# A change to a kernel

A Trainium2 kernel in raw Bass. Each change is traced through the code before it is run; then its result is given, and at the end why.

## The inputs

From the reference program:

~~~python
kernel_name = 'mk_adaln_d1_jaxref_r4_0fc955'
~~~

The reference program's inputs, by name, type and shape:

~~~text
L0_attn_x: float32 [2, 2048, 256]
L0_attn_ln_w: float32 [256]
L0_attn_ln_b: float32 [256]
L0_attn_f_W_in: float32 [1024, 256]
L0_attn_f_W_conv: float32 [512, 4]
L0_attn_f_b_conv: float32 [512]
L0_attn_f_W_x: float32 [48, 512]
L0_attn_f_W_dt: float32 [512, 16]
L0_attn_f_b_dt: float32 [512]
L0_attn_f_A_log: float32 [512, 16]
L0_attn_f_D: float32 [512]
L0_attn_f_W_out: float32 [256, 512]
L0_attn_b_W_in: float32 [1024, 256]
L0_attn_b_W_conv: float32 [512, 4]
L0_attn_b_b_conv: float32 [512]
L0_attn_b_W_x: float32 [48, 512]
L0_attn_b_W_dt: float32 [512, 16]
L0_attn_b_b_dt: float32 [512]
L0_attn_b_A_log: float32 [512, 16]
L0_attn_b_D: float32 [512]
L0_attn_b_W_out: float32 [256, 512]
L0_ffn_gate_w: float32 [8, 256]
L0_ffn_w1: float32 [8, 256, 256]
L0_ffn_b1: float32 [8, 256]
L0_ffn_w2: float32 [8, 256, 256]
L0_ffn_b2: float32 [8, 256]
L0_ffn_w3: float32 [8, 256, 256]
L0_ffn_b3: float32 [8, 256]
L0_ffn_sw1: float32 [512, 256]
L0_ffn_sw2: float32 [512, 256]
L0_ffn_sw3: float32 [256, 512]
L0_c: float32 [2, 256]
L0_wmod: float32 [256, 1536]
~~~

## The kernel

This version passes the check below. Parts that the changes do not touch are left out, as marked.

~~~python
from contextlib import ExitStack
import concourse.bass as bass
from concourse import mybir
ALU = mybir.AluOpType
ACT = mybir.ActivationFunctionType
AX_X = mybir.AxisListType.X
F32 = mybir.dt.float32
U32 = mybir.dt.uint32
I32 = mybir.dt.int32
P = 128
BATCH, SEQ, DM = 2, 2048, 256
DI = 2 * DM
# ... lines 13 to 16 left out
TB = 512
NBLK = BATCH * SEQ // TB
# ... lines 19 to 21 left out
NC = DI // P
GN = 4
NG = DS // GN
CH = P // GN
UNITS = NC * GN
STEPS = 2 * NBLK
ALL_UNITS = STEPS * UNITS
# ... lines 29 to 42 left out
ORDER = [0, 3, 1, 2, 4, 7, 5, 6]
X_LOADS = [0, 1, 2, 2, 3, 3, 3, 3]
LAST = NBLK - 1
ROUTE = 8
S_G, S_U, S_O = (3, 5), (4, 6), (7, 4)
F_CONST = 15
TAKEN = [n for n in range(NBLK) if n not in (SEG, NBLK - 1)] + [NBLK - 1, SEG]
XP_AT = [(15, 0), (15, 2), (3, 0), (3, 2)]
CONV_AT = [(2, 1), (2, 2), (5, 1), (6, 0)]
OUT_AT = [(4, 1), (5, 0)]
# ... lines 53 to 74 stand in the diff
BANK_USE = bank_uses()
MOD_ORDER = [(0, 0), (1, 0), (0, 1), (0, 2), (1, 1), (1, 2)]
# ... lines 77 to 87 stand in the diff
    return sum(keeps_state(u) for u in range(U + 1))
def mixer_and_experts(nc, A, out):
    with ExitStack() as top:
        sem = lambda name: top.enter_context(nc.semaphore(name))
        dram = lambda name, shape: nc.dram_tensor(name, shape, F32, kind="Internal").ap()
        xnT_dram = dram("xnT_scratch", (NBLK, P, KD * TB))
        t_dram = dram("t_scratch", (NBLK, P, NT * DM))
        bc_dram = dram("bc_scratch", (2, 2, 1, NG, GN, TB))
        dt_dram = dram("dt_scratch", (2, NC, GN, CH, TB))
        dtu_dram = dram("dtu_scratch", (2, CH, TB))
# ... lines 98 to 101 left out
        psum = top.enter_context(nc.psum_tensor("psum", [P, 8, TB], F32))
# ... lines 103 to 105 left out
        keep = lambda name, shape, dt=F32: top.enter_context(nc.sbuf_tensor(name, shape, dt))
        ident = keep("ident", [P, P])
        mix = ExitStack()
        sb2 = lambda name, shape, dt=F32: mix.enter_context(nc.sbuf_tensor(name, shape, dt))
# ... lines 110 to 121 left out
        neg_a = sb2("neg_a", [P, 2, UNITS, NG])
# ... lines 123 to 130 left out
        state = sb2("state", [P, 2, UNITS, NG, 1])
        sp_tmp = sb2("sp_tmp", [P, NC, TB])
        t_blk = sp_tmp[:, 0:2, :].rearrange("p a b -> p (a b)")
        x_dbl = sp_tmp[0:48, NC - 1, :]
        dt = sb2("dt", [P, NC, TB])
        dtu = dt
        with_decays = nc.sbuf_base
        dt_rep = sb2("dt_rep", [P, 2, GN, TB])
        dtu_rep = sb2("dtu_rep", [P, 1, TB])
# ... lines 140 to 170 left out
        before = sb3("before", [P, P])
# ... lines 172 to 240 left out
        part = lambda at, n, m: flat[:, at * DM:(at + n * m) * DM].rearrange("p (n d) -> p n d", n=n)
        hx = part(0, 4, 2)
        yt = part(8, 4, 1)
        xtT = part(12, 2, 1)
        hs = part(14, 2, 1)
        hsT = part(16, 2, 1)
        xt = flat[:, 18 * DM:18 * DM + 4 * ROW].rearrange("p (n d) -> p n d", n=4)
        row_gate = part(24, 2, 1)
# ... lines 249 to 279 left out
        xnT_full = sem("xnT_full")
        xnT_copied = sem("xnT_copied")
        xnT_stored = [sem("xnT_stored0"), sem("xnT_stored1")]
        xnT_loaded = [sem("xnT_loaded0"), sem("xnT_loaded1")]
        taps_loaded = [sem("taps_loaded0"), sem("taps_loaded1")]
        bank_full = [sem("bank_full0"), sem("bank_full1")]
        bank_free = [sem("bank_free0"), sem("bank_free1")]
        xp_ready = sem("xp_ready")
# ... lines 288 to 299 stand in the diff
        dtu_loaded = sem("dtu_loaded")
        xc_done = sem("xc_done")
        sz_done = sem("sz_done")
        pool_mult_done = sem("pool_mult_done")
        vector_mult_done = sem("vector_mult_done")
        exp_done = sem("exp_done")
        scan_done = sem("scan_done")
        prod_done = sem("prod_done")
# ... lines 308 to 376 left out
        def take_bank(pe, kind, q, index):
            n = BANK_USE[kind, q, index]
            if n >= 2:
                pe.wait_ge(bank_free[n % 2], n // 2)
            return PS_P + n % 2, bank_full[n % 2]
        def filled(eng, kind, q, index):
            n = BANK_USE[kind, q, index]
            eng.wait_ge(bank_full[n % 2], n // 2 + 1)
            return PS_P + n % 2, bank_free[n % 2]
        def drained(eng, kind, q, index):
            n = BANK_USE[kind, q, index]
            eng.wait_ge(bank_free[n % 2], n // 2 + 1)
        def turn_bank(n, kd):
            return PS_Y if n == LAST else 2 * ((n - 1) % 2) + kd
        def mult_ready(eng, U):
            if on_pool(U):
                eng.wait_ge(pool_mult_done, pool_mults(U))
# ... lines 394 to 398 left out
        def b_ready(eng, U):
            eng.wait_ge(b_loaded, 16 * GN * (U // UNITS + 1))
# ... lines 401 to 413 left out
        def _(sp):
# ... lines 415 to 439 left out
            def load_xnT(q):
# ... lines 441 to 443 left out
                filled(sp, "z", q - 2, 3)
                sp.dma_start(xnT[:, q % 2].rearrange("p k t -> p (k t)"), xnT_dram[block_of(q)]
                             ).then_inc(xnT_loaded[q % 2], 16)
            def load_taps(q, c):
                if NC * q + c >= 2:
                    filled(sp, "conv", *divmod(NC * q + c - 2, NC))
                sp.dma_start(taps[:, c % 2].rearrange("p t m -> p (t m)"), taps_dram[NC * (q % 2) + c]
                             ).then_inc(taps_loaded[c % 2], 16)
            def spread_rows(q):
                drained(sp, "xdbl", q, 0)
                if q >= 2:
                    sp.wait_ge(b_loaded, 16 * GN * (q - 1))
                    sp.wait_ge(c_loaded, 16 * GN * (q - 1))
# ... lines 457 to 460 left out
                if q >= 2:
                    last = UNITS * (q - 1) - 1
                    mult_ready(sp, last)
                    mult_ready(sp, last - 1)
                    sp.wait_ge(prod_done, last + 1)
                for wide, is_c, loaded in ((b_rep, 0, b_loaded), (c_rep, 1, c_loaded)):
                    for a in range(GN):
                        sp.dma_start(wide[q % 2][a * CH:(a + 1) * CH, :, :],
# ... lines 469 to 503 stand in the diff
                    drained(sp, "out", q, b)
                sp.dma_start(t_dram[block_of(q)], t_blk).then_inc(t_stored, 16)
            for k in range(6):
                load_taps(*divmod(k, NC))
            spread_rows(0)
            store_dt(0, 0)
# ... lines 510 to 531 stand in the diff
                spread_dt(q, 3)
                if q + 2 < STEPS:
# ... lines 534 to 545 stand in the diff
            sp.wait_ge(prod_done, UNITS * (STEPS - 1))
            sp.wait_ge(chunk_summed, NC * (STEPS - 1))
            sp.wait_ge(mod_stored, 16)
            for dst, name in ((gate, "gate"), (fmod, None)):
                sp.dma_start(dst[:], mod_dram if name is None else A[name]).then_inc(f_gate_loaded, 16)
            def load_block(p):
                n = TAKEN[p]
                if p >= 2:
# ... lines 554 to 569 left out
            store_sum(STEPS - 1)
            sp.wait_ge(t_stored, 16 * STEPS)
# ... lines 572 to 612 left out
        def _(pool):
            nc.gpsimd.memset(ident[:], 0.0).then_inc(consts, 1)
# ... lines 615 to 617 left out
            nc.gpsimd.affine_select(out=ident[:], in_=ident[:], compare_op=ALU.not_equal, fill=1.0,
                                    base=0, pattern=[[-1, P]], channel_multiplier=1).then_inc(consts, 1)
            nc.gpsimd.memset(no_halo[:], 0.0).then_inc(zeroed, 1)
            for n, away in enumerate(range(-P + CH, P, CH)):
# ... lines 622 to 624 left out
            def power(n, ln):
                part = slice(ORDER[n] * NT, (ORDER[n] + 1) * NT)
                pool.wait_ge(p1_var, 2 * n + ln + 1)
                nc.gpsimd.tensor_tensor(rstd[:, ln, part], rstd[:, ln, part], minus_half[:], ALU.pow
# ... lines 629 to 632 left out
            for D in range(2):
                if D == 1:
                    power(0, 0)
                for c in range(NC):
                    nc.gpsimd.tensor_tensor(
                        taps_out[:, NC * D + c], ident[:].rearrange("p (a m) -> p a m", a=1).broadcast_to((P, TAPS, P)),
                        w_conv[:, D, c, :].rearrange("p (t a) -> p t a", a=1).broadcast_to((P, TAPS, P)),
                        ALU.mult).then_inc(taps_built, 1)
            power(0, 1)
# ... lines 642 to 653 stand in the diff
                pool.wait_ge(dtu_loaded, 16 * GN * n)
                b_ready(pool, U)
                dbu_free(pool, U)
                nc.gpsimd.tensor_tensor(dbu[:, U % DBU, :, :], dtu_rep[:].broadcast_to((P, NG, TB)),
                                        b_rep[U // UNITS % 2][:], ALU.mult).then_inc(pool_mult_done, 1)
            def weigh(U):
                q = U // UNITS
                if U % UNITS == 0:
                    pool.wait_ge(c_loaded, 16 * GN * (q + 1))
# ... lines 663 to 694 left out
                    pool.wait_ge(f_count, 5)
                    nc.gpsimd.tensor_copy(tile_no[:], count_i[:]).then_inc(f_const, 1)
                    nc.gpsimd.tensor_copy(token_no[:], token_i[:]).then_inc(f_const, 1)
                    nc.gpsimd.tensor_copy(landed[:], landed_i[:].rearrange("p a b -> p (a b)")).then_inc(f_const, 1)
                if t == 9:
                    nc.gpsimd.tensor_copy(trash_no[:], trash_i[:]).then_inc(f_const, 1)
                    nc.gpsimd.tensor_copy(region[:], region_i[:]).then_inc(f_const, 1)
                    nc.gpsimd.tensor_copy(carry[:], region_i[:]).then_inc(f_const, 1)
# ... lines 703 to 737 stand in the diff
            for p in range(2):
                norm_power(p)
            def scatter(p, k):
                n, m = TAKEN[p], 2 * p + k
                pool.wait_ge(a_slots, m + 1)
                pool.wait_ge(scaled, (NT + 2) * (m + 1))
                for tt in range(NT):
                    nc.gpsimd.indirect_dma_start(
# ... lines 746 to 761 left out
            def tiles(s, r):
# ... lines 763 to 773 left out
                nc.gpsimd.indirect_dma_start(
                    out, bass.IndirectOffsetOnAxis(ap=target_u[:, r:r + 1], axis=0), yt[:, r % 4, :], None,
                    compute_op=ALU.add).then_inc(y_stored[r % 4], 16)
            tile_loop(pool, tiles)
        @block.scalar
        def _(act):
# ... lines 780 to 787 left out
            for b, j, parts in ((0, 0, (0, 1)), (1, 0, (0, 1)), (0, 1, (None,)), (0, 2, (1, 0)), (1, 1, (None,)),
                                (1, 2, (1, 0))):
                act.wait_ge(mod_full, mod_order(b, j) + 1)
                for n, add in enumerate(parts):
# ... lines 792 to 794 left out
                    if add:
                        nc.scalar.activation(out_, in_, ACT.Identity, bias=1.0).then_inc(mod_copied, 1)
                    else:
                        nc.scalar.activation(out_, in_, ACT.Copy).then_inc(mod_copied, 1)
# ... lines 799 to 801 left out
            for D in range(2):
                for c in range(NC):
                    nc.scalar.activation(diag_d[:, D, c, :], ident[:], ACT.Copy, scale=d_skip[:, D, c:c + 1]
                                         ).then_inc(diag_done, 1)
            act.wait_ge(neg_a_done, 1)
            nc.scalar.activation(neg_a[:], neg_a[:], ACT.Copy, scale=-1.0).then_inc(neg_a_done, 1)
            act.wait_ge(ln_loaded, 32)
            def copy_turned(n, kd):
                act.wait_ge(xnT_full, KD * n + kd + 1)
                if n == 0:
                    bank, free = filled(act, "turn", 0, kd)
                else:
                    bank, free = turn_bank(n, kd), None
# ... lines 815 to 817 left out
                nc.scalar.activation(dst, psum[:, bank, :], ACT.Identity, scale=ln_w[:, kd:kd + 1],
                                     bias=ln_b[:, kd:kd + 1]).then_inc(xnT_copied, 1)
                if n == 0:
                    act.wait_ge(xnT_copied, kd + 1)
                    act.sem_inc(free, 1)
# ... lines 823 to 834 left out
            def copy_xp(q, c):
                k = NC * q + c
                D = q % 2
                before, body, after = ((slice(0, HALO), slice(HALO, HALO + TB), slice(TB - HALO, TB)) if D == 0 else
                                       (slice(TB, TB + HALO), slice(0, TB), slice(0, HALO)))
                if k >= 2:
                    filled(act, "conv", *divmod(k - 2, NC))
                if q // 2 % SEG == 0:
                    nc.scalar.activation(xp[:, c % 2, before], no_halo[:], ACT.Copy).then_inc(xp_ready, 1)
                else:
                    act.wait_ge(xp_ready, 3 * (k - 2 * NC + 1))
                    nc.scalar.activation(xp[:, c % 2, before], halo[:, D, c, :], ACT.Copy).then_inc(xp_ready, 1)
                bank, free = filled(act, "x", q, c)
                nc.scalar.activation(xp[:, c % 2, body], psum[:, bank, :], ACT.Copy).then_inc(xp_ready, 1)
                act.wait_ge(xp_ready, 3 * k + 2)
                nc.scalar.activation(halo[:, D, c, :], xp[:, c % 2, body][:, after], ACT.Copy).then_inc(xp_ready, 1)
                act.sem_inc(free, 1)
            def copy_z(q, c):
                if c == 0 and q > 0:
                    filled(act, "out", q - 1, 1)
# ... lines 855 to 857 left out
                bank, free = filled(act, "z", q, c)
                nc.scalar.activation(sz[:, c, :], psum[:, bank, :], ACT.Copy).then_inc(free, 1)
            def copy_out(q, b):
                bank, free = filled(act, "out", q, b)
                nc.scalar.activation(t_blk[:, b * TB:(b + 1) * TB], psum[:, bank, :], ACT.Copy).then_inc(free, 1)
            def silu_z(q):
                for c in (NC - 2, NC - 1):
                    drained(act, "z", q, c)
                nc.scalar.activation(sz[:], sz[:], ACT.Silu).then_inc(sz_done, 1)
                nc.scalar.preload_act_table_set(EXP_AND_LN)
            def copy_conv(q, c):
                if c == 0 and q >= 2:
                    act.wait_ge(chunk_summed, NC * (q - 1))
                bank, free = filled(act, "conv", q, c)
                nc.scalar.activation(xc[:, q % 2, c, :], psum[:, bank, :], ACT.Identity,
                                     bias=b_conv[:, q % 2, c:c + 1]).then_inc(free, 1)
            def silu_xc(q):
                for c in (NC - 2, NC - 1):
                    drained(act, "conv", q, c)
# ... lines 877 to 889 stand in the diff
                    act.wait_ge(bc_stored, 16 * (q + 1))
                bank, free = filled(act, "dt", q, c)
                nc.scalar.activation(dt[:, c, :], psum[:, bank, :], ACT.Relu,
                                     bias=b_dt[:, q % 2, c:c + 1]).then_inc(sp_relu, 1)
                nc.scalar.activation(sp_tmp[:, c, :], psum[:, bank, :], ACT.Abs,
# ... lines 895 to 905 stand in the diff
                act.wait_ge(scan_done, NG * (U + 1))
                nc.scalar.activation(state[:, q % 2, u, :, :], hst[:, U % RING, :, last:last + 1], ACT.Copy
                                     ).then_inc(state_saved, 1)
            def decay(U, i):
                q, u = divmod(U, UNITS)
                G, j = divmod(U, GN)
                K = NG * U + i
                if j == 0 and i == 0:
                    act.wait_ge(dt_loaded[G % 2], 16 * GN * (G // 2 + 1))
                if K >= 4:
                    act.wait_ge(scan_done, K - 3)
                nc.scalar.activation(psum[:, PS_A + i, :], dt_rep[:, G % 2, j, :], ACT.Exp,
# ... lines 918 to 924 left out
            copy_block(1)
            for c in range(2, NC):
                copy_xp(0, c)
            copy_block(2)
            for c in range(2, NC):
                copy_conv(0, c)
            silu_xc(0)
# ... lines 932 to 941 stand in the diff
            copy_block(5)
            act.wait_ge(w_late, 32)
            nc.scalar.activation(w_out[:], w_out[:], ACT.Copy, scale=0.5).then_inc(w_out_done, 1)
            copy_block(6)
            act.wait_ge(neg_a_done, 2)
            for T in range(ALL_UNITS):
                q, t = divmod(T, UNITS)
                ahead = q + 1 < STEPS
                for n in range(NG):
                    if n == 3 and T > 0 and keeps_state(T - 1):
                        save_state(T - 1)
                    decay(T, n)
                    if T == 0 and n == 3:
                        copy_block(LAST)
                    if q > 0 and (t, n) in OUT_AT:
                        copy_out(q - 1, OUT_AT.index((t, n)))
                    if (t, n) in Z_AT:
                        copy_z(q, Z_AT.index((t, n)))
                    if (t, n) == SILU_Z_AT:
                        silu_z(q)
                    if ahead:
                        if (t, n) in CONV_AT:
                            copy_conv(q + 1, CONV_AT.index((t, n)))
                        if (t, n) == SILU_X_AT:
                            silu_xc(q + 1)
                        if (t, n) in XP_AT[2:]:
                            copy_xp(q + 1, XP_AT.index((t, n)))
                        if (t, n) == XDBL_AT:
# ... lines 970 to 977 stand in the diff
            act.wait_ge(pool_mult_done, pool_mults(ALL_UNITS - 1))
            act.wait_ge(f_const, F_CONST)
            nc.scalar.activation(send[:].rearrange("p m t d -> p (m t d)"),
                                 no_halo[:, 0:1].broadcast_to((P, 4 * NT * ROW)), ACT.Copy).then_inc(trash_set, 1)
            act.wait_ge(trash_set, 1)
            nc.scalar.activation(trash[:, :, DM], trash_no[:], ACT.Copy).then_inc(trash_set, 1)
            def turned(n):
                if n >= 2:
                    act.wait_ge(s_u_full, NC * (n - 1))
                for kd in range(KD):
                    act.wait_ge(t_full[kd], n + 1)
                    nc.scalar.activation(h2T[:, n % 2, kd, :], psum[:, kd, :], ACT.Copy).then_inc(t_free[kd], 1)
# ... lines 990 to 998 left out
            def scale_tokens(p, k):
# ... lines 1000 to 1005 left out
                for tt in range(NT):
                    t = n * NT + tt
                    nc.scalar.activation(send[:, m % 4, tt, 0:DM], h2[:, t, :], ACT.Copy, scale=weight[:, k, t:t + 1]
                                         ).then_inc(scaled, 1)
                nc.scalar.activation(send[:, m % 4, :, DM], token_no[:, rows_of(n)], ACT.Copy).then_inc(scaled, 1)
                nc.scalar.activation(send[:, m % 4, :, DM + 1:ROW],
                                     batch_flag[:, n // SEG:n // SEG + 1, :].broadcast_to((P, NT, BATCH)), ACT.Copy
                                     ).then_inc(scaled, 1)
            copy_out(STEPS - 1, 0)
            for n in range(NBLK):
                turned(n)
                if n == 0:
                    copy_out(STEPS - 1, 1)
# ... lines 1019 to 1030 left out
            def copy_tile(s, r):
# ... lines 1032 to 1034 left out
                nc.scalar.activation(xtT[:, r % 2, :], psum[:, r % 2, 0:DM], ACT.Copy).then_inc(xtT_copied, 1)
# ... lines 1036 to 1040 left out
            def begin_gate(s, r, m):
# ... lines 1042 to 1044 left out
                nc.scalar.activation(row_gate[:, r % 2, :], fmod[:, 0, 3, :], ACT.Copy, scale=xt[:, r % 4, DM + 1:DM + 2]
                                     ).then_inc(gate_begun, 1)
            def copy_hidden(s, r):
# ... lines 1048 to 1050 left out
                nc.scalar.activation(hsT[:, r % 2, :], psum[:, 4 + r % 2, 0:DM], ACT.Copy).then_inc(hsT_copied, 1)
# ... lines 1052 to 1067 left out
        def _(dve):
            def statistics(ln, n):
# ... lines 1070 to 1081 left out
                part = slice(k * NT, (k + 1) * NT)
                nc.vector.tensor_scalar(rstd[:, ln, part], mv[:, ln, part, 1], EPS, None, ALU.add).then_inc(p1_var, 1)
            def modulate(n):
# ... lines 1085 to 1092 left out
                for tt in range(NT):
                    tile = H[:, k * NT + tt, :]
                    dve.wait_ge(p1_scaled, NT * n + tt + 1)
                    nc.vector.scalar_tensor_tensor(tile, tile, rstd[:, 0, k * NT + tt:k * NT + tt + 1], mod[:, b, 0, :],
                                                   ALU.mult, ALU.add).then_inc(h_done, 1)
# ... lines 1098 to 1106 left out
            def bound_gates():
                dve.wait_ge(mod_copied, 10)
                for n, j in enumerate((2, 5)):
# ... lines 1110 to 1116 left out
                    nc.vector.scalar_tensor_tensor(mod[:, :, j, :], mod_sign[:], -1.0, mod_abs[:], ALU.add, ALU.mult
# ... lines 1118 to 1132 left out
            def multiply(U):
# ... lines 1134 to 1136 left out
                nc.vector.tensor_tensor(dbu[:, U % DBU, :, :],
                                        psum[:, PS_U:PS_U + 1, :].broadcast_to((P, NG, TB)),
                                        b_rep[U // UNITS % 2][:], ALU.mult).then_inc(vector_mult_done, 1)
            def scan(U, i):
                q, u = divmod(U, UNITS)
                backward = q % 2 == 1
                if i == 0:
                    mult_ready(dve, U)
                    if U >= RING:
                        dve.wait_ge(chunk_summed, (U - RING) // GN + 1)
                start = 0.0 if q // 2 % SEG == 0 else state[:, q % 2, u, i, :]
                dve.wait_ge(exp_done, NG * U + i + 1)
                nc.vector.tensor_tensor_scan(
                    time_order(hst[:, U % RING, i, :], backward), time_order(psum[:, PS_A + i, :], backward),
                    time_order(dbu[:, U % DBU, i, :], backward), start, ALU.mult, ALU.add).then_inc(scan_done, 1)
            def row(n, j, count):
                return fmod[:, n // SEG, j:j + 1, :].broadcast_to((P, count, DM))
            def norm_statistics(p):
# ... lines 1155 to 1160 left out
                nc.vector.tensor_tensor(block_x1, block_x1, tin[:, half], ALU.add).then_inc(f_x1, 1)
# ... lines 1162 to 1168 left out
                nc.vector.tensor_scalar(fvar[:, half], fmv[:, half, :, 1], EPS, None, ALU.add).then_inc(f_var, 1)
            def norm_apply(p):
# ... lines 1171 to 1176 left out
                for tt in range(NT):
                    t = n * NT + tt
                    dve.wait_ge(f_norm, NT * p + tt + 1)
                    nc.vector.scalar_tensor_tensor(h2[:, t, :], h2[:, t, :], frstd[:, half, tt:tt + 1],
                                                   fmod[:, n // SEG, 1, :], ALU.mult, ALU.add).then_inc(f_h2, 1)
# ... lines 1182 to 1190 left out
            def rank_experts(p):
# ... lines 1192 to 1199 left out
                chain(nc.vector.tensor_reduce(fsum[:], sc, axis=AX_X, op=ALU.add))
# ... lines 1201 to 1210 left out
                chain(nc.vector.tensor_tensor(cmp_gt[:], cmp_gt[:], cmp_eq[:], ALU.add))
                chain(nc.vector.tensor_reduce(rank[:, rows_of(n), :], cmp_gt[:], axis=AX_X, op=ALU.add))
# ... lines 1213 to 1220 left out
            def place_tokens(p):
# ... lines 1222 to 1224 left out
                counted(nc.vector.tensor_tensor(
                    place[:], psum[:, 2, NT * NE:2 * NT * NE].rearrange("p (t e) -> p t e", t=NT),
                    carry[:].rearrange("p (a e) -> p a e", a=1).broadcast_to((P, NT, NE)), ALU.add))
                settle()
                nc.vector.tensor_tensor(carry[:], carry[:], psum[:, 2, 2 * NT * NE:2 * NT * NE + NE], ALU.add
# ... lines 1230 to 1237 left out
                for k in range(2):
                    nc.vector.tensor_reduce(weight[:, k, rows], picked_w[:, k], axis=AX_X, op=ALU.add
                                            ).then_inc(a_weights, 1)
                for k in range(2):
                    counted(nc.vector.tensor_reduce(slot[:, k, rows], picked[:, k], axis=AX_X, op=ALU.add))
# ... lines 1243 to 1252 left out
            def add_shared(j):
                for b in range(2):
# ... lines 1255 to 1263 left out
                    nc.vector.tensor_tensor(half_x1, half_x1, o_tmp[:], ALU.add).then_inc(s_x1, 1)
# ... lines 1265 to 1267 left out
            for T in range(ALL_UNITS):
                q, t = divmod(T, UNITS)
                if T + 1 < ALL_UNITS and not on_pool(T + 1):
                    multiply(T + 1)
                if T == 2:
# ... lines 1273 to 1275 left out
                for i in range(NG):
                    scan(T, i)
# ... lines 1278 to 1287 left out
            dve.wait_ge(scan_done, NG * ALL_UNITS)
            h = hst[:, (ALL_UNITS - 1) % RING, :, :]
            nc.vector.tensor_tensor(h, h, c_rep[(STEPS - 1) % 2][:], ALU.mult).then_inc(prod_done, 1)
# ... lines 1291 to 1294 left out
            gate_y(STEPS - 1, NC - 1)
# ... lines 1296 to 1325 left out
            counted(nc.vector.tensor_reduce(n_tiles[:], cmp_n, axis=AX_X, op=ALU.add))
            settle()
            counted(nc.vector.tensor_tensor(n_before[:], lower[:], across(n_tiles[:], NE), ALU.mult))
            counted(nc.vector.tensor_scalar(jump[:], n_tiles[:], -float(P), float(REGION), ALU.mult, ALU.add))
            settle()
            counted(nc.vector.tensor_reduce(end_tile[:], n_before[:], axis=AX_X, op=ALU.add))
            settle()
            counted(nc.vector.tensor_tensor(end_tile[:], end_tile[:], n_tiles[:], ALU.add))
# ... lines 1334 to 1338 left out
            counted(nc.vector.tensor_reduce(expert[:], cmp_s[:], axis=AX_X, op=ALU.add))
# ... lines 1340 to 1344 left out
            counted(nc.vector.tensor_reduce(first_row[:], jumps[:], axis=AX_X, op=ALU.add))
            settle()
            nc.vector.scalar_tensor_tensor(first_row_u[:], tile_no[:], float(P), first_row[:], ALU.mult, ALU.add
                                           ).then_inc(a_tables, 1)
            nc.vector.scalar_tensor_tensor(follows_u[:, 1:TILES], changes[:, 1:TILES], 16.0, landed[:, 0:TILES - 1],
                                           ALU.mult, ALU.add).then_inc(a_tables, 1)
# ... lines 1351 to 1355 left out
            def bias_hidden(s, r):
# ... lines 1357 to 1360 left out
                nc.vector.tensor_tensor(hx[:, r % 4:r % 4 + 1, :], psum[:, 2 + r % 2:3 + r % 2, :],
                                        b13[:, bass.ds(e, 1), :], ALU.add).then_inc(hx_done, 1)
                nc.vector.tensor_copy(target_u[:, r:r + 1], xt[:, r % 4, DM:DM + 1]).then_inc(target_kept, 1)
            def gate_rows(s, r):
                dve.wait_ge(gate_begun, s + 1)
                nc.vector.scalar_tensor_tensor(row_gate[:, r % 2, :], fmod[:, 1, 3, :], xt[:, r % 4, DM + 2:DM + 3],
                                               row_gate[:, r % 2, :], ALU.mult, ALU.add).then_inc(gate_done, 1)
# ... lines 1368 to 1371 left out
            def bias_result(s, r):
# ... lines 1373 to 1376 left out
                nc.vector.tensor_tensor(yt[:, r % 4:r % 4 + 1, :], psum[:, 6 + r % 2:7 + r % 2, 0:DM],
                                        b2[:, bass.ds(e, 1), :], ALU.add).then_inc(y_biased, 1)
# ... lines 1379 to 1391 left out
        def _(pe):
# ... lines 1393 to 1400 left out
            def turn_xn(n, kd):
                if kd == 0:
                    pe.wait_ge(p1_norm, NT * (n + 1))
                if n == 0:
                    bank = take_bank(pe, "turn", 0, kd)[0]
                else:
                    bank = turn_bank(n, kd)
# ... lines 1408 to 1413 left out
                for tt in range(NT):
                    ins = nc.tensor.transpose(psum[:, bank, tt * P:(tt + 1) * P],
                                              xn[:, n % 3, tt, kd * P:(kd + 1) * P], ident[:])
# ... lines 1417 to 1423 left out
            def project_x(q, c):
# ... lines 1425 to 1433 left out
                bank, full = take_bank(pe, "x", q, c)
                for k in range(KD):
                    ins = nc.tensor.matmul(psum[:, bank, :], w_in[:, q % 2, k, c * P:(c + 1) * P],
                                           xnT[:, q % 2, k, :], start=(k == 0), stop=(k == KD - 1))
                ins.then_inc(full, 1)
            def project_z(q, c):
                bank, full = take_bank(pe, "z", q, c)
                for k in range(KD):
                    ins = nc.tensor.matmul(psum[:, bank, :], w_in[:, q % 2, k, DI + c * P:DI + (c + 1) * P],
                                           xnT[:, q % 2, k, :], start=(k == 0), stop=(k == KD - 1))
                ins.then_inc(full, 1)
            def convolve(q, c):
# ... lines 1446 to 1448 left out
                bank, full = take_bank(pe, "conv", q, c)
                for j in range(TAPS):
                    at = j if q % 2 == 0 else HALO - j
                    ins = nc.tensor.matmul(psum[:, bank, :], taps[:, c % 2, j, :], xp[:, c % 2, at:at + TB],
                                           start=(j == 0), stop=(j == TAPS - 1))
                ins.then_inc(full, 1)
            def project_out(q, b):
# ... lines 1456 to 1458 left out
                bank, full = take_bank(pe, "out", q, b)
                nc.tensor.matmul(psum[:, bank, :], ident[:], t_blk[:, b * TB:(b + 1) * TB], start=True, stop=False)
                for half in range(2):
                    tok = slice((2 * b + half) * P, (2 * b + half + 1) * P)
                    for c in range(NC):
                        ins = nc.tensor.matmul(psum[:, bank, half * DM:(half + 1) * DM],
                                               sz[:, c, tok], w_out[:, q % 2, c, :],
                                               start=False, stop=(half == 1 and c == NC - 1))
                ins.then_inc(full, 1)
            def project_xdbl(q):
                pe.wait_ge(xc_done, q + 1)
                bank, full = take_bank(pe, "xdbl", q, 0)
                for c in range(NC):
                    ins = nc.tensor.matmul(psum[0:48, bank, :], w_x[:, q % 2, c, :], xc[:, q % 2, c, :],
                                           start=(c == 0), stop=(c == NC - 1))
                ins.then_inc(full, 1)
            def project_dt(q, c):
                if c == 0:
                    drained(pe, "xdbl", q, 0)
                bank, full = take_bank(pe, "dt", q, c)
# ... lines 1479 to 1484 stand in the diff
                if j == 0:
                    pe.wait_ge(dtu_done, G + 1)
                if U > 0:
                    pe.wait_ge(vector_mult_done, vector_mults(U) - 1)
                part = slice(CH * j, CH * (j + 1))
                nc.tensor.matmul(psum[:, PS_U, :], same[part, :], dtu[part, c, :], start=True, stop=True
                                 ).then_inc(u_full, 1)
            def sum_chunk(G):
                q, c = divmod(G, NC)
                if G > 0:
                    pe.wait_ge(yg_done, G)
                nc.tensor.matmul(psum[:, PS_Y, :], diag_d[:, q % 2, c, :], xc[:, q % 2, c, :], start=True, stop=False)
                pe.wait_ge(prod_done, GN * (G + 1))
                for i in range(NG):
                    for j in range(GN):
                        ins = nc.tensor.matmul(psum[CH * j:CH * (j + 1), PS_Y, :], same[:, 0:CH],
                                               hst[:, (GN * G + j) % RING, i, :], start=False, stop=(i == NG - 1))
# ... lines 1502 to 1507 left out
            turn_block(1)
            for c in range(2, NC):
                project_x(0, c)
            turn_block(2)
            for c in range(2, NC):
                convolve(0, c)
            turn_block(3)
            pe.wait_ge(w_loaded, 16 * 5)
# ... lines 1516 to 1521 stand in the diff
            turn_block(5)
            turn_block(6)
            pe.wait_ge(same_set, 8)
            spread_input(0)
            convolve(1, 0)
            turn_xn(LAST, 0)
            spread_input(1)
# ... lines 1529 to 1532 left out
            for T in range(ALL_UNITS):
                q, t = divmod(T, UNITS)
                ahead = q + 1 < STEPS
                if ahead:
                    if t == 0:
                        convolve(q + 1, 1)
                    if t == 2:
                        project_x(q + 1, 2)
                    if t == 5:
# ... lines 1542 to 1554 stand in the diff
                    project_z(q, 0)
                if t == 7:
                    project_z(q, 2)
                if q + 2 < STEPS:
                    if t == 14:
                        project_x(q + 2, 0)
                    if t == 15:
                        convolve(q + 2, 0)
                if t % GN == 1 and T > GN:
                    sum_chunk(T // GN - 1)
                if T + 2 < ALL_UNITS and not on_pool(T + 2):
                    spread_input(T + 2)
                if t == 2 and ahead:
                    project_x(q + 1, 3)
                if t == 3 and q > 0:
                    project_out(q - 1, 1)
                if t == 4 and ahead:
                    convolve(q + 1, 2)
                if t == 6:
# ... lines 1574 to 1579 stand in the diff
                n = TAKEN[p]
                pe.wait_ge(f_h2, NT * (p + 1))
                for kd in range(KD):
                    if p > 0:
                        pe.wait_ge(t_free[kd], p)
                    for tt in range(NT):
                        ins = nc.tensor.transpose(psum[:, kd, tt * P:(tt + 1) * P],
                                                  h2[:, n * NT + tt, kd * P:(kd + 1) * P], ident[:])
# ... lines 1588 to 1609 left out
            def shared_hidden(c, j):
                for bank, w, free, full in ((S_G[c % 2], sw1, s_silu, s_g_full), (S_U[c % 2], sw2, s_u, s_u_full)):
                    if NC * j + c > 1:
                        pe.wait_ge(free, NC * j + c - 1)
                    if bank == S_O[1] and j > 0:
                        pe.wait_ge(s_o_mul, 2 * j)
                    for k in range(KD):
                        ins = nc.tensor.matmul(psum[:, bank, :], w[:, k, c * P:(c + 1) * P], h2T[:, j % 2, k, :],
                                               start=(k == 0), stop=(k == KD - 1))
                    ins.then_inc(full, 1)
            def shared_out(j):
                pe.wait_ge(s_u, NC * (j + 1))
                for b in range(2):
                    if b == 0 and j > 0:
                        pe.wait_ge(s_o_mul, 2 * j - 1)
                    for half in range(2):
                        tok = slice((2 * b + half) * P, (2 * b + half + 1) * P)
# ... lines 1627 to 1632 left out
            sum_chunk(ALL_UNITS // GN - 1)
            project_out(STEPS - 1, 0)
            turn(0)
            project_out(STEPS - 1, 1)
# ... lines 1637 to 1639 left out
            for b in range(2):
                drained(pe, "out", STEPS - 1, b)
# ... lines 1642 to 1660 left out
            def turn_tile(s, r, m):
# ... lines 1662 to 1664 left out
                for k in range(KD):
                    ins = nc.tensor.transpose(psum[:, r % 2, k * P:(k + 1) * P], xt[:, r % 4, k * P:(k + 1) * P], ident[:])
# ... lines 1667 to 1677 left out
            def turn_hidden(s, r):
# ... lines 1679 to 1681 left out
                for k in range(KD):
                    ins = nc.tensor.transpose(psum[:, 4 + r % 2, k * P:(k + 1) * P],
                                              hs[:, r % 2, k * P:(k + 1) * P], ident[:])
# ... lines 1685 to 1711 left out
def states_on_partitions(w):
    w = w.reshape(NC * GN, CH, NG, GN)
    return w.transpose(3, 1, 0, 2).reshape(P, UNITS, NG)
def lay_out(inputs):
# ... lines 1716 to 1719 left out
    out = {
        "x": a["attn_x"].reshape(NBLK, NT, P, DM).transpose(0, 2, 1, 3).reshape(NBLK, P, NT * DM),
        "cT": on_partitions(a["c"].T),
# ... lines 1723 to 1725 left out
        "w_in": stack([on_partitions(w.T) for w in both("W_in")]),
        "w_x": stack([on_partitions(w.T) for w in (np.concatenate([both("W_x")[0][DR:], both("W_x")[0][:DR]]),
                                                   both("W_x")[1])]),
        "w_dt": np.concatenate([both("W_dt")[1].T, np.zeros((DR, DI), np.float32), both("W_dt")[0].T]),
        "w_out": stack([on_partitions(w.T) for w in both("W_out")]),
# ... lines 1731 to 1735 left out
        "gate": on_partitions(a["ffn_gate_w"].T),
        "sw1": on_partitions(a["ffn_sw1"].T),
        "sw2": on_partitions(a["ffn_sw2"].T),
        "sw3": on_partitions(a["ffn_sw3"].T),
    }
    w = {n: stack([on_partitions(w.T) for w in a["ffn_w" + n]]) for n in "123"}
# ... lines 1742 to 1759 left out
~~~

## The check

Each version is built for the chip and then run in the instruction-level simulator with its race detector on. The run must end, and the outputs must be finite and agree with the reference within bounds. A version can fail by a data race, a semaphore race, a deadlock, NaN or inf, wrong values, a read of memory that it has not written, or a refusal by the build. The simulator fills memory that was never written with NaN and refuses most reads of bytes that still belong to an earlier tile. The race detector takes semaphore waits and drains, with what follows from them, as order. Queue order serves between TensorE's matmuls and transposes, except in the row-tile case below; on another engine it does not order a compute instruction's write after an earlier compute instruction's read, whatever the distance. It also counts as data races, when nothing orders them, two engines on one PSUM bank and 32-partition quadrant, reads included; two matmuls from different row tiles of one tiling mode into one bank and quadrant; and two Pool instructions in which different Q7 cores both read or both write the same 16 partitions, the cores being counted from each operand's start partition. A wait on an engine's compute instruction covers its earlier compute instructions. Most reads of SBUF or PSUM bytes last written under another tensor's name are refused, padding included.

## Change 1, to the kernel above

~~~diff
--- before.py
+++ after.py
@@ -53,22 +53,23 @@
 SILU_X_AT = (6, 3)
 Z_AT = [(7, 1), (7, 3), (8, 1), (8, 3)]
 SILU_Z_AT = (8, 3)
-XDBL_AT = (9, 1)
-DT_AT = [(11, 0), (11, 1), (11, 3), (13, 2)]
+XDBL_AT = (9, 0)
+DT_AT = [(10, 1), (11, 0), (12, 0), (13, 1)]
+COPY_DT_AT = [(11, 2), (12, 2), (13, 3), (14, 2)]
 EXP_AND_LN = "natural_log_exp_and_others"
-LOG_AT = [(11, 3), (13, 3)]
-LOG_PART = [slice(0, NC - 1), slice(NC - 1, NC)]
-FIRST_LOG = [slice(0, 1), slice(1, NC)]
+POOL_UNITS = (3, 7, 9, 11, 15)
+def softplus_uses(q):
+    return [("dt", q, 0), ("dt", q, 1), ("sum", q, 0), ("dt", q, 2), ("sum", q, 1), ("dt", q, 3), ("sum", q, 2), ("sum", q, 3)]
 def bank_uses():
     uses = [("turn", 0, 0), ("turn", 0, 1), ("x", 0, 0), ("x", 0, 1), ("conv", 0, 0), ("conv", 0, 1), ("x", 0, 2), ("x", 0, 3),
-            ("conv", 0, 2), ("conv", 0, 3), ("xdbl", 0, 0)] + [("dt", 0, c) for c in range(NC)]
+            ("conv", 0, 2), ("conv", 0, 3), ("xdbl", 0, 0)] + softplus_uses(0)
     uses += [("x", 1, 0), ("x", 1, 1), ("conv", 1, 0)]
     for q in range(STEPS):
         uses += [("conv", q + 1, 1), ("x", q + 1, 2), ("x", q + 1, 3), ("out", q - 1, 0), ("out", q - 1, 1)]
         uses += [("conv", q + 1, 2), ("conv", q + 1, 3)]
         uses += [("z", q, c) for c in range(NC)]
         uses += [("xdbl", q + 1, 0)]
-        uses += [("dt", q + 1, c) for c in range(NC)]
+        uses += softplus_uses(q + 1)
         uses += [("x", q + 2, 0), ("x", q + 2, 1), ("conv", q + 2, 0)]
     uses += [("out", STEPS - 1, 0), ("out", STEPS - 1, 1)]
     return {use: n for n, use in enumerate(u for u in uses if 0 <= u[1] < STEPS)}
@@ -77,11 +78,11 @@
 def mod_order(b, j):
     return MOD_ORDER.index((b, j))
 def on_pool(U):
-    return U % GN == GN - 1
+    return U % UNITS in POOL_UNITS
 def vector_mults(U):
     return U + 1 - pool_mults(U)
 def pool_mults(U):
-    return (U + 1) // GN
+    return len(POOL_UNITS) * (U // UNITS) + sum(u <= U % UNITS for u in POOL_UNITS)
 def keeps_state(U):
     return U // UNITS // 2 % SEG < SEG - 1
 def states_kept(U):
@@ -288,12 +289,11 @@
         bc_stored = sem("bc_stored")
         b_loaded = sem("b_loaded")
         c_loaded = sem("c_loaded")
-        dt_stored = sem("dt_stored")
+        dt_stored = [sem("dt_stored0"), sem("dt_stored1")]
         dt_loaded = [sem("dt_loaded0"), sem("dt_loaded1")]
         sp_relu = sem("sp_relu")
         sp_exp = sem("sp_exp")
         sp_done = sem("sp_done")
-        dt_done = sem("dt_done")
         dtu_done = sem("dtu_done")
         u_full = sem("u_full")
         dtu_stored = sem("dtu_stored")
@@ -469,35 +469,37 @@
                                      bc_dram[q % 2, is_c, :, :, a, :].broadcast_to((CH, NG, TB))
                                      ).then_inc(loaded, 16)
             def store_dt(q, c):
-                sp.wait_ge(dt_done, NC * q + c + 1)
+                drained(sp, "sum", q, c)
                 if q >= 2:
                     sp.wait_ge(dt_loaded[c % 2], 16 * GN * ((NC * (q - 2) + c) // 2 + 1))
-                sp.dma_start(dt_dram[q % 2, c].rearrange("j d t -> (j d) t"), dt[:, c, :]).then_inc(dt_stored, 16)
+                sp.dma_start(dt_dram[q % 2, c].rearrange("j d t -> (j d) t"), dt[:, c, :]).then_inc(dt_stored[c % 2], 16)
             def spread_dt(q, c):
                 G = NC * q + c
-                sp.wait_ge(dt_stored, 16 * (G + 1))
+                sp.wait_ge(dt_stored[c % 2], 16 * (G // 2 + 1))
                 if G >= 2:
                     sp.wait_ge(exp_done, NG * GN * (G - 1))
                 for a in range(GN):
                     sp.dma_start(dt_rep[a * CH:(a + 1) * CH, c % 2, :, :],
                                  dt_dram[q % 2, c].rearrange("j d t -> d j t")).then_inc(dt_loaded[c % 2], 16)
-            def spread_dtu(q, c):
-                G = NC * q + c
-                sp.wait_ge(dtu_done, G + 1)
-                if G >= 2:
-                    sp.wait_ge(dtu_loaded, 16 * GN * (G - 1))
-                sp.dma_start(dtu_dram[G % 2], dtu[P - CH:P, c, :]).then_inc(dtu_stored, 16)
-                sp.wait_ge(dtu_stored, 16 * (G + 1))
-                if G > 0:
-                    sp.wait_ge(pool_mult_done, G)
+            def spread_dtu(q, u):
+                c, j = divmod(u, GN)
+                n = pool_mults(UNITS * q + u)
+                sp.wait_ge(dtu_done, NC * q + c + 1)
+                if n > 2:
+                    sp.wait_ge(dtu_loaded, 16 * GN * (n - 2))
+                sp.dma_start(dtu_dram[n % 2], dtu[CH * j:CH * (j + 1), c, :]).then_inc(dtu_stored, 16)
+                sp.wait_ge(dtu_stored, 16 * n)
+                if n > 1:
+                    sp.wait_ge(pool_mult_done, n - 1)
                 for a in range(GN):
-                    sp.dma_start(dtu_rep[a * CH:(a + 1) * CH, 0, :], dtu_dram[G % 2]).then_inc(dtu_loaded, 16)
+                    sp.dma_start(dtu_rep[a * CH:(a + 1) * CH, 0, :], dtu_dram[n % 2]).then_inc(dtu_loaded, 16)
             def load_sum(q):
                 if q > 0:
                     sp.wait_ge(t_stored, 16 * q)
                 else:
                     sp.wait_ge(h_stored, 16 * NBLK)
-                sp.wait_ge(dt_done, NC * min(q + 1, STEPS - 1) + 2)
+                for c in range(2):
+                    drained(sp, "sum", min(q + 1, STEPS - 1), c)
                 sp.dma_start(t_blk, t_dram[block_of(q)]).then_inc(t_loaded, 16)
             def store_sum(q):
                 for b in range(2):
@@ -510,22 +512,23 @@
             spread_dt(0, 0)
             sp.wait_ge(mod_step, 8)
             sp.dma_start(mod_dram, mod[:, :, 2:6, :]).then_inc(mod_stored, 16)
-            spread_dtu(0, 0)
+            spread_dtu(0, POOL_UNITS[0])
             store_dt(0, 1)
+            store_dt(0, 2)
             for q in range(STEPS):
                 spread_dt(q, 1)
-                store_dt(q, 2)
+                store_dt(q, 3)
                 if q + 1 < STEPS:
                     load_taps(q + 1, 2)
                     load_taps(q + 1, 3)
                 if q > 0:
                     load_sum(q - 1)
-                spread_dtu(q, 1)
+                spread_dtu(q, 7)
                 spread_dt(q, 2)
-                store_dt(q, 3)
                 if q > 0:
                     store_sum(q - 1)
-                spread_dtu(q, 2)
+                spread_dtu(q, 9)
+                spread_dtu(q, 11)
                 if q + 2 < STEPS:
                     load_taps(q + 2, 0)
                     load_taps(q + 2, 1)
@@ -534,12 +537,13 @@
                     load_xnT(q + 2)
                 if q + 1 < STEPS:
                     spread_rows(q + 1)
-                spread_dtu(q, 3)
+                spread_dtu(q, 15)
                 if q + 1 < STEPS:
                     store_dt(q + 1, 0)
                     spread_dt(q + 1, 0)
-                    spread_dtu(q + 1, 0)
                     store_dt(q + 1, 1)
+                    spread_dtu(q + 1, 3)
+                    store_dt(q + 1, 2)
             load_sum(STEPS - 1)
             filled(sp, "z", STEPS - 1, NC - 1)
             sp.wait_ge(xp_ready, 3 * NC * STEPS)
@@ -642,12 +646,8 @@
             for n in range(1, LAST):
                 for ln in range(2):
                     power(n, ln)
-            def add_dt(q, c):
-                part = LOG_PART if q > 0 else FIRST_LOG
-                pool.wait_ge(sp_done, 2 * q + (1 if c < part[0].stop else 2))
-                nc.gpsimd.tensor_tensor(dt[:, c, :], dt[:, c, :], sp_tmp[:, c, :], ALU.add).then_inc(dt_done, 1)
             def step_input(q, c):
-                pool.wait_ge(dt_stored, 16 * (NC * q + c + 1))
+                pool.wait_ge(dt_stored[c % 2], 16 * ((NC * q + c) // 2 + 1))
                 nc.gpsimd.tensor_tensor(dtu[:, c, :], dt[:, c, :], xc[:, q % 2, c, :], ALU.mult).then_inc(dtu_done, 1)
             def multiply(U):
                 n = pool_mults(U)
@@ -703,35 +703,24 @@
             def norm_power(p):
                 pool.wait_ge(f_var, p + 1)
                 nc.gpsimd.tensor_tensor(frstd[:, p % 2], fvar[:, p % 2], minus_half3[:], ALU.pow).then_inc(f_rstd, 1)
-            add_dt(0, 0)
             power(LAST, 0)
             step_input(0, 0)
             power(LAST, 1)
-            add_dt(0, 1)
             step_input(0, 1)
             for T in range(ALL_UNITS):
                 q, t = divmod(T, UNITS)
                 ahead = q + 1 < STEPS
-                if t % GN == 1:
+                if T + 2 < ALL_UNITS and on_pool(T + 2):
                     multiply(T + 2)
-                if ahead:
-                    if t == 12:
-                        add_dt(q + 1, 0)
-                    if t == 13:
-                        step_input(q + 1, 0)
-                    if t == 14:
-                        add_dt(q + 1, 1)
+                if t == 12 and ahead:
+                    step_input(q + 1, 0)
                 if T > 0:
                     weigh(T - 1)
                 if t == 0:
-                    add_dt(q, 2)
-                if t == 3:
                     step_input(q, 2)
-                if t == 4:
-                    add_dt(q, 3)
-                if t == 7:
+                if t == 6:
                     step_input(q, 3)
-                if t == 15 and ahead:
+                if t == 14 and ahead:
                     step_input(q + 1, 1)
                 if q == STEPS - 1:
                     constants(t)
@@ -877,13 +866,15 @@
                 nc.scalar.activation(xc[:, q % 2], xc[:, q % 2], ACT.Silu).then_inc(xc_done, 1)
                 nc.scalar.preload_act_table_set(EXP_AND_LN)
             def copy_x_dbl(q):
-                act.wait_ge(dt_done, NC * q)
+                if q > 0:
+                    drained(act, "sum", q - 1, NC - 1)
                 bank, free = filled(act, "xdbl", q, 0)
                 nc.scalar.activation(x_dbl, psum[0:48, bank, :], ACT.Copy).then_inc(free, 1)
             def softplus(q, c):
+                k = NC * q + c
                 if q > 0:
                     act.wait_ge(u_full, vector_mults(UNITS * (q - 1) + GN * c + 2))
-                    act.wait_ge(dtu_stored, 16 * (NC * (q - 1) + c + 1))
+                    act.wait_ge(dtu_stored, 16 * pool_mults(UNITS * (q - 1) + GN * c + GN - 1))
                 if c == 0 and q >= 2:
                     act.wait_ge(t_stored, 16 * (q - 1))
                 if c == NC - 1:
@@ -895,11 +886,11 @@
                                      bias=b_dt[:, q % 2, c:c + 1]).then_inc(free, 1)
                 drained(act, "dt", q, c)
                 nc.scalar.activation(sp_tmp[:, c, :], sp_tmp[:, c, :], ACT.Exp, scale=-1.0).then_inc(sp_exp, 1)
-            def softplus_log(q, part):
-                chunks = LOG_PART[part] if q > 0 else FIRST_LOG[part]
-                act.wait_ge(sp_exp, NC * q + chunks.stop)
-                nc.scalar.activation(sp_tmp[:, chunks, :], sp_tmp[:, chunks, :], ACT.Ln, bias=1.0
-                                     ).then_inc(sp_done, 1)
+                act.wait_ge(sp_exp, k + 1)
+                nc.scalar.activation(sp_tmp[:, c, :], sp_tmp[:, c, :], ACT.Ln, bias=1.0).then_inc(sp_done, 1)
+            def copy_dt(q, c):
+                bank, free = filled(act, "sum", q, c)
+                nc.scalar.activation(dt[:, c, :], psum[:, bank, :], ACT.Copy).then_inc(free, 1)
             def save_state(U):
                 q, u = divmod(U, UNITS)
                 last = TB - 1 if q % 2 == 0 else 0
@@ -932,10 +923,13 @@
             copy_block(3)
             copy_x_dbl(0)
             softplus(0, 0)
-            softplus_log(0, 0)
-            for c in range(1, NC):
-                softplus(0, c)
-            softplus_log(0, 1)
+            copy_dt(0, 0)
+            softplus(0, 1)
+            softplus(0, 2)
+            copy_dt(0, 1)
+            softplus(0, 3)
+            copy_dt(0, 2)
+            copy_dt(0, 3)
             copy_block(4)
             for c in range(2):
                 copy_xp(1, c)
@@ -970,8 +964,8 @@
                             copy_x_dbl(q + 1)
                         if (t, n) in DT_AT:
                             softplus(q + 1, DT_AT.index((t, n)))
-                        if (t, n) in LOG_AT:
-                            softplus_log(q + 1, LOG_AT.index((t, n)))
+                        if (t, n) in COPY_DT_AT:
+                            copy_dt(q + 1, COPY_DT_AT.index((t, n)))
                     if q + 2 < STEPS and (t, n) in XP_AT[:2]:
                         copy_xp(q + 2, XP_AT.index((t, n)))
             act.wait_ge(scan_done, NG * ALL_UNITS)
@@ -1479,6 +1473,12 @@
                 rows = slice(ROWS, ROWS + DR) if q % 2 == 0 else slice(0, DR)
                 nc.tensor.matmul(psum[:, bank, :], w_dt[rows, c * P:(c + 1) * P], x_dbl[rows, :],
                                  start=True, stop=True).then_inc(full, 1)
+            def sum_parts(q, c):
+                pe.wait_ge(sp_relu, NC * q + c + 1)
+                bank, full = take_bank(pe, "sum", q, c)
+                nc.tensor.matmul(psum[:, bank, :], ident[:], dt[:, c, :], start=True, stop=False)
+                pe.wait_ge(sp_done, NC * q + c + 1)
+                nc.tensor.matmul(psum[:, bank, :], ident[:], sp_tmp[:, c, :], start=False, stop=True).then_inc(full, 1)
             def spread_input(U):
                 G, j = divmod(U, GN)
                 c = G % NC
@@ -1516,6 +1516,9 @@
             project_xdbl(0)
             for c in range(NC):
                 project_dt(0, c)
+                if c > 0:
+                    sum_parts(0, c - 1)
+            sum_parts(0, NC - 1)
             turn_block(4)
             for c in range(2):
                 project_x(1, c)
@@ -1542,13 +1545,8 @@
                         convolve(q + 1, 3)
                     if t == 8:
                         project_xdbl(q + 1)
-                    if t == 10:
-                        project_dt(q + 1, 0)
-                        project_dt(q + 1, 1)
-                    if t == 11:
-                        project_dt(q + 1, 2)
-                    if t == 13:
-                        project_dt(q + 1, 3)
+                    if t in range(9, 9 + NC):
+                        project_dt(q + 1, t - 9)
                 if t == 3 and q > 0:
                     project_out(q - 1, 0)
                 if t == 6:
@@ -1574,6 +1572,8 @@
                     project_z(q, 1)
                 if t == 7:
                     project_z(q, 3)
+                if t in range(10, 10 + NC) and ahead:
+                    sum_parts(q + 1, t - 10)
                 if t == 14 and q + 2 < STEPS:
                     project_x(q + 2, 1)
             def turn(p):
~~~

### Trace

**Step 1. Hunks, in order.**
- Constants: `XDBL_AT`, `DT_AT`, new `COPY_DT_AT`, `POOL_UNITS`; `LOG_*` go. `bank_uses` gains a "sum" use per chunk in the two PS_P banks.
- `on_pool`, `pool_mults`: five Pool units a step (3, 7, 9, 11, 15) instead of four.
- Semaphores: `dt_stored` becomes a pair, `dt_done` goes.
- SP: `store_dt`, `spread_dt`, `spread_dtu(q, u)`, `load_sum` waits, and their order.
- Pool: `add_dt` goes; `step_input` and `multiply` move.
- ACT: Ln per chunk in `softplus`; `copy_dt` writes dt from PSUM; `copy_x_dbl` wait.
- PE: `sum_parts`, with identity matmuls of dt and sp_tmp; `project_dt` at t=9..12, sums at t=10..13.

**Step 2. Does PE take banks in list order?** List after z: xdbl, dt0, dt1, sum0, dt2, sum1, dt3, sum2, sum3, x0, x1, conv0. PE: t=8 xdbl; t=9 dt0; t=10 dt1, then sum0 in the later block; t=11 dt2, sum1; t=12 dt3, sum2; t=13 sum3; t=14 x0, x1; t=15 conv0. These agree. The prologue emits dt0, dt1, sum0, dt2, sum1, dt3, sum2, sum3, as listed, numbers 11 to 18.

**Step 3. Does ACT drain each parity in order?** Prologue: dt0(11), sum0(13), dt1(12), dt2(14), sum1(15), dt3(16), sum2(17), sum3(18). ACT drains sum0 before dt1, against the list. Odd gives 11, 13, 15, 17 and even gives 12, 14, 16, 18, so the counts on `bank_free[n % 2]` stay exact. In the loop: (10,1) dt0, (11,0) dt1, (11,2) sum0, (12,0) dt2, (12,2) sum1, (13,1) dt3, (13,3) sum2, (14,2) sum3, in list order.

**Step 4. Can prologue PE and ACT lock?** sum0 takes 13 once 11 is drained, and needs sp_relu 1 and sp_done 1; `softplus(0, 0)` gives all three. ACT's `copy_dt(0, 0)` then passes. dt2 (14) needs 12, drained by `softplus(0, 1)`, next in ACT. sum1 (15) needs 13, drained. dt3 (16) needs 14, drained by `softplus(0, 2)`. sum2 needs 15, drained by `copy_dt(0, 1)` before `softplus(0, 3)`. sum3 needs 16. `softplus(0, 3)` also waits bc_stored, from `spread_rows(0)`, which SP issues before any `store_dt`. No cycle.

**Step 5. Same in the loop.** PE t=9 dt0 wants z3 drained (8,3) and xdbl drained (9,0). t=10 dt1 wants xdbl; sum0 wants (10,1). t=11 dt2 wants dt1 at (11,0); sum1 wants sum0 at (11,2). t=12 dt3 wants dt2 at (12,0), for which `decay` needs scan_done 12*4-3=45 within the step, that is scan(11,0). That scan needs mult(11) from Pool t=9 and DVE's mult(12), whose `spread_input(12)` is PE t=10. sum2 wants sum1 at (12,2), needing scan(11,2). t=13 sum3 wants dt3 at (13,1), needing scan(12,1) and unit 13's mult, with `spread_input(13)` at PE t=11. t=14 x0 wants sum2 (13,3), whose matmul is PE t=12; x1 wants sum3 (14,2). Each dependency points backward.

**Step 6. Does `sum_chunk` at t=13 close a circle?** It waits prod_done through unit 11, Pool's `weigh` at t=12, behind `step_input(q+1, 0)`. That waits dt_stored[0] of `store_dt(q+1, 0)`, which needs sum0 drained: PE t=10, ACT (11,2). SP reaches it after `spread_dtu(q, 15)`, which needs dtu_done 4q+4 (Pool t=6) and pool_mult_done 5q+4 (Pool t=9). No circle.

**Step 7. SP order through a step.** `spread_dtu(q, 7)` needs mult(3), Pool t=1. `spread_dt(q, 2)` needs chunk 0's exps. `store_sum(q-1)` needs out drained, (5,0). `spread_dtu(q, 9)` needs dtu_done 4q+3 (Pool t=0) and mult(7), Pool t=5. `spread_dtu(q, 11)` needs mult(9), Pool t=7. Then taps and `spread_dt(q, 3)`, wanted at ACT t=12. `spread_rows(q+1)` needs (9,0). `spread_dtu(q+1, 3)` needs mult(15), Pool t=13, and step_input at t=12. Pool's t=14 `step_input(q+1, 1)` needs `store_dt(q+1, 1)`, issued just before it. `store_dt(q+1, 2)` needs (13,3), then step q+1's `spread_dt` needs step q's last exps. All resolve.

**Step 8. Is a DMA semaphore met by mixed increments?** The DMA page warns of two transfers in flight on one semaphore. dt_stored[0]: store(0,0), wait 16, then store(0,2), wait 32 in `spread_dt(0, 2)`, then store(1,0), wait 48. dt_stored[1]: store(0,1), wait 16 in `spread_dt(0, 1)`, then store(0,3), wait 32 in `spread_dt(0, 3)`, then store(1,1). Each semaphore holds one DMA at a time, so Pool's waits are exact too. dtu_stored is awaited after each store. dtu_loaded: n's loads are issued after pool_mult_done n-1, and that multiply awaited 64*(n-1).

**Step 9. dtu_dram and dtu_rep.** n=1 uses row 1, n=2 row 0, n=3 row 1 after dtu_loaded 64. Last n = 80 waits 64*78. dtu_rep is single and guarded by `pool_mult_done, n - 1`. Safe.

**Step 10. Overwriting dt in `softplus`.** Readers of the old chunk: PE's last vector unit is GN*c+2 = 2, 6, 10, 14, and all four are vector units in the new set. The DMA count is pool_mults at 3, 7, 11, 15 = 1, 2, 4, 5, so chunk 2's two stores are both covered. `copy_dt` overwrites dt after bank_full from the second matmul; PE queue order covers the first. Pool's in-place `step_input` waits on the store DMA, which follows `drained(sp, "sum", q, c)`, so PE's and ACT's accesses precede it.

**Step 11. sp_tmp aliases.** x_dbl is slot 3: `softplus(q, 3)` follows dt3's bank_full and bc_stored. `copy_x_dbl(q)` follows the drain of sum(q-1,3), whose matmul read slot 3. t_blk is slots 0 and 1: `load_sum(q-1)` waits sum(q,0) and sum(q,1) drained, after all readers; `softplus(q+1, 0)` waits t_stored 16*q. Ln waits sp_exp k+1, and PE waits sp_done k+1.

**Step 12. Vector and Pool split.** `spread_input(10)` waits vector_mults(10)-1, so mult(8) is done before PS_U is rewritten. Skipping unit 9 is harmless, since the j=0 units 0, 4, 8, 12 still carry the dtu_done wait. `spread_rows` waits on unit 15 (Pool) and 14 (vector), each its engine's last. The bodies of `dbu_free` and the waits in DVE's `multiply` are left out.

**Step 13. Arithmetic and legality.** The sum is relu(x) + ln(1+exp(-|x|)): identity matmuls, `start=True` then `start=False`, no other matmul between them, 512 fp32 in one bank. The PSUM page requires first-flag then accumulate, and this does so. Exp and Ln share the preloaded set. The DMA slice `dtu[CH*j:CH*(j+1)]` is contiguous partitions. The semaphore total is unchanged, and no printed line still uses dt_done.

**Step 14. Weighing.** No fault was found. The riskiest access is `copy_dt` rewriting dt, followed by Pool's in-place multiply; `drained(sp, "sum", q, c)` together with `pool.wait_ge(dt_stored[c % 2], ...)` closes it. The remaining doubt is in unseen lines: `dbu_free` and last-step memory reuse. The forecast is a pass.

Verdict before the run: it passes the check (chance of passing: 84 in 100).

### Result

The version passed the check. It also gave the right result on a Trainium2 chip.

## Why change 1 passed

A near version failed with a semaphore race:

~~~text
SemaphoreRace: SP (I-116) waits for semaphore $149 dt_stored >= 32, which can be met by SP (I-112) (incremented it to 32) and also by SP (I-114) (incremented it to 48): on hardware the wait may pass after either.
~~~

From that version to this one:

~~~diff
--- before.py
+++ after.py
@@ -290,5 +290,5 @@
         b_loaded = sem("b_loaded")
         c_loaded = sem("c_loaded")
-        dt_stored = sem("dt_stored")
+        dt_stored = [sem("dt_stored0"), sem("dt_stored1")]
         dt_loaded = [sem("dt_loaded0"), sem("dt_loaded1")]
         sp_relu = sem("sp_relu")
@@ -473,8 +473,8 @@
                 if q >= 2:
                     sp.wait_ge(dt_loaded[c % 2], 16 * GN * ((NC * (q - 2) + c) // 2 + 1))
-                sp.dma_start(dt_dram[q % 2, c].rearrange("j d t -> (j d) t"), dt[:, c, :]).then_inc(dt_stored, 16)
+                sp.dma_start(dt_dram[q % 2, c].rearrange("j d t -> (j d) t"), dt[:, c, :]).then_inc(dt_stored[c % 2], 16)
             def spread_dt(q, c):
                 G = NC * q + c
-                sp.wait_ge(dt_stored, 16 * (G + 1))
+                sp.wait_ge(dt_stored[c % 2], 16 * (G // 2 + 1))
                 if G >= 2:
                     sp.wait_ge(exp_done, NG * GN * (G - 1))
@@ -648,5 +648,5 @@
                     power(n, ln)
             def step_input(q, c):
-                pool.wait_ge(dt_stored, 16 * (NC * q + c + 1))
+                pool.wait_ge(dt_stored[c % 2], 16 * ((NC * q + c) // 2 + 1))
                 nc.gpsimd.tensor_tensor(dtu[:, c, :], dt[:, c, :], xc[:, q % 2, c, :], ALU.mult).then_inc(dtu_done, 1)
             def multiply(U):
~~~

The easiest place to break is SP's new order. `store_dt(0, 1)` and `store_dt(0, 2)` are now issued back to back before `spread_dt(0, 1)`. Later, `store_dt(q + 1, 2)` is likewise issued before the next `spread_dt(q, 1)`.

In the near version both stores raised one `dt_stored`, and `spread_dt(0, 1)` waited for 16 * 2 = 32. The message has I-112 raising it to 32, I-114 raising it to 48 and I-116 waiting for 32. By these counts they are the stores of chunks 1 and 2 and that wait, which is SP's only wait for 32 on this semaphore.

The DMA page gives the rule. A DMA's increments arrive from up to 16 engines that finish independently, so two DMAs in flight on one semaphore can meet a wait before the earlier one has landed.

`then_inc(dt_stored[c % 2], 16)` separates them by parity. Semaphore 0 sees store(0,0), a wait for 16, store(0,2), a wait for 32, then store(1,0). Semaphore 1 sees store(0,1), a wait for 16, store(0,3), then a wait for 32. Every wait of SP comes before its next store on the same semaphore.

Pool's `step_input` uses the same pair and counts. Its in-place product therefore waits until the store has finished reading `dt`.

The new bank order also holds, because PE takes the "dt" and "sum" uses in list order and ACT keeps that order within each parity.

The trace in hindsight. Step 8 decided it. It cited the page's warning about two transfers on one semaphore and walked semaphore 0 through 16, 32 and 48 and semaphore 1 through 16 and 32, which is exactly what the near version's message turns on. Steps 2 to 7 rightly close the bank order and the possible cycles. The counts recompute: uses 11 to 18, `scan_done` 45 for (12, 0), 7 vector multiplies before `spread_input(10)`, and 80 Pool multiplies.



The doubts left open in steps 12 and 14, the body of `dbu_free`, the waits in DVE's `multiply` and the memory reuse of the last step, rest on left-out lines. The check's pass settles them for the checker; the correct chip result agrees but does not prove every order.

To carry over. When a reordering issues a second DMA before the wait for the first, check whether both raise one semaphore. If they do, and a wait counts the first but not the second while nothing orders the second's increments after that wait or after the increments it counts, split it so that each semaphore has only one DMA in flight, and recount every wait on it, on every engine.
